# A change to a kernel

A Trainium2 kernel in raw Bass. Each change is traced through the code before it is run; then its result is given, and at the end why.

## The inputs

From the reference program:

~~~python
kernel_name = 'mk_adaln_d1_jaxref_r2_28e614'
~~~

The reference program's inputs, by name, type and shape:

~~~text
L0_attn_u: float32 [4, 1024, 2048]
L0_attn_Lambda_ri: float32 [64, 2]
L0_attn_p_ri: float32 [64, 2]
L0_attn_q_ri: float32 [64, 2]
L0_attn_Vc_ri: float32 [64, 64, 2]
L0_attn_Ct_ri: float32 [1, 64, 2]
L0_attn_Bp: float32 [64, 1]
L0_attn_D: float32 [1]
L0_attn_log_step: float32 [1]
L0_ffn_W: float32 [2048, 2048]
L0_ffn_bias: float32 [2048]
L0_ffn_A: float32 [16, 16, 2048]
L0_ffn_Bf: float32 [16, 2048, 16]
L0_ffn_coeffs: float32 [16]
L0_ffn_scales: float32 [16]
L0_c: float32 [4, 2048]
L0_wmod: float32 [2048, 12288]
~~~

## The kernel

This version passes the check below. Parts that the changes do not touch are left out, as marked.

~~~python
import math
from contextlib import ExitStack
import numpy as np
import concourse.bass as bass
from concourse import mybir
F32 = mybir.dt.float32
F32R = mybir.dt.float32r
ALU = mybir.AluOpType
ACT = mybir.ActivationFunctionType
AX = mybir.AxisListType
P = 128
D = 2048
ROWS = 4096
BATCH = 4
NB = D // P
G = 512
NG = ROWS // G
GPB = NG // BATCH
N_STATE = 64
NMOD = 6
SA, CA, GA, SB, CB, GB, GBIAS = range(NMOD + 1)
# ... lines 22 to 31 left out
def semaphores(nc, ctx, names):
    return {n: ctx.enter_context(nc.semaphore(n)) for n in names.split()}
# ... lines 34 to 46 left out
def over_later_groups(eng, step):
    with eng.Fori(0, (NG - 2) // 2) as i:
        step((2 * i + 1, 1, i))
        step((2 * i + 2, 0, i + 1))
    step((NG - 1, 1, BATCH - 1))
def following(group):
    g, par, b = group
# ... lines 54 to 58 left out
def is_last(group):
    return isinstance(group[0], int) and group[0] == NG - 1
# ... lines 61 to 81 left out
def fold_semaphores(nc, ctx, half):
    names = ("bf_in bf_sc bf_hi_rdy bf_lo_rdy A_hi_rdy A_lo_rdy ps_rdy sum_rdy hi_rdy lo_rdy "
             + " ".join(f"A_in{n}" for n in range(A_RING)) + " " + " ".join(f"W_in{n}" for n in range(W_RING)))
    return {n: ctx.enter_context(nc.semaphore(f"f{half}_{n}")) for n in names.split()}
def load_a(sp, io, L, S, d):
    if d >= A_RING:
        sp.wait_ge(S["A_hi_rdy"], d - A_RING + 1)
        sp.wait_ge(S["A_lo_rdy"], d - A_RING + 1)
    sp.dma_start(L["A"][:, d % A_RING], io["A"][:, d]).then_inc(S[f"A_in{d % A_RING}"], 16)
def load_bf_a(sp, io, L, S, half):
    for d in range(A_RING):
        load_a(sp, io, L, S, d)
    for e in range(ER):
        if e > 0:
            sp.wait_ge(S["bf_lo_rdy"], e)
        sp.dma_start(L["bf"][:], io["bf"][half, :, e, :]).then_inc(S["bf_in"], 16)
def load_w(sp, io, L, S, half, n):
    d, c = divmod(n, 2)
    sp.dma_start(L["W"][n % W_RING][:], io["W"][half, d, :, c * G:(c + 1) * G]).then_inc(S[f"W_in{n % W_RING}"], 16)
def a_high(nc, act, L, S, d):
    act.wait_ge(S[f"A_in{d % A_RING}"], 16 * (d // A_RING + 1))
    if d >= 2:
        act.wait_ge(S["ps_rdy"], 2 * (d - 1))
    nc.scalar.activation(L["A_hi"][:, d % 2], L["A"][:, d % A_RING], ACT.Copy).then_inc(S["A_hi_rdy"], 1)
def a_low(nc, dve, L, S, d):
    dve.wait_ge(S["A_hi_rdy"], d + 1)
    nc.vector.tensor_tensor(L["A_lo"][:, d % 2], L["A"][:, d % A_RING], L["A_hi"][:, d % 2], ALU.subtract
                            ).then_inc(S["A_lo_rdy"], 1)
def bf_high(nc, act, L, S, half):
    for e in range(ER):
        act.wait_ge(S["bf_sc"], e + 1)
        nc.scalar.activation(L["bf_hi"][half][:, e, :], L["bf"][:], ACT.Copy).then_inc(S["bf_hi_rdy"], 1)
def bf_low(nc, dve, L, S, half, fw):
    for e in range(ER):
        dve.wait_ge(S["bf_in"], 16 * (e + 1))
        nc.vector.tensor_scalar(L["bf"][:], L["bf"][:], fw[:, 2, e:e + 1], None, ALU.mult).then_inc(S["bf_sc"], 1)
        dve.wait_ge(S["bf_hi_rdy"], e + 1)
        nc.vector.tensor_tensor(L["bf_lo"][half][:, e, :], L["bf"][:], L["bf_hi"][half][:, e, :], ALU.subtract
# ... lines 120 to 127 stand in the diff
SW = SLICE * P
NW1 = SLICES * NB
W1_RING = 8
W1_SHORT = W1_RING // 2
AHEAD1 = [8, 7, 5]
W2_COLS = 3 * D // 6
W2_RING = 2
TURNS = W2_COLS // 4 // P
NC = 4
CB4 = NB // NC
KH = D // 2
def w1_slot(n):
    slot = n % (W1_RING if n < NW1 // 2 else W1_SHORT)
    if n < NW1 // 2:
        return slot, n // W1_RING + 1
    return slot, NW1 // 2 // W1_RING + (n - NW1 // 2) // W1_SHORT + 1
def phase_a(nc, io, keep):
    modT, S_hi, S_lo, ones, epsc = keep["modT"], keep["S_hi"], keep["S_lo"], keep["ones"], keep["eps"]
    L, F0, fw = keep["L"], keep["F0"], keep["fw"]
    with ExitStack() as ctx:
        sb = lambda n, s, d=F32: ctx.enter_context(nc.sbuf_tensor(n, s, d))
        base = nc.sbuf_base
        sb("a_slab", [P, 168 * KB // 4])
        at = lambda n, kib, s, d=F32: nc.alloc_sbuf_tensor_at(n, s, d, offset=base + int(kib * KB))
        X = [at(f"a_x{n}", 64 * n, [P, NB, G]) for n in range(2)]
        H = at("a_h", 32, [P, NB, G])
        h_hi = at("a_h_hi", 96, [P, NB, G], F32R)
        h_lo = at("a_h_lo", 128, [P, NB, G], F32R)
        w2 = at("a_w2", 160, [P, W2_RING, W2_COLS])
        w1 = [[at(f"a_w1{n}{m}", kib + 2 * (n % W1_SHORT), [P, SW]) for m, kib in enumerate(places)]
              for n in range(W1_RING) for places in [((120, 152, 160), (104, 112, 144))[n // W1_SHORT]]]
        trig = at("k_trig", 64, [P, 2, KH])
# ... lines 160 to 176 left out
        bvec = at("k_b", 138.75, [P, 2])
        V = at("k_V", 138.875, [P, 2, 8])
        pr = at("k_pr", 139, [P, 4, 4])
        vv = at("k_vv", 139.125, [P, 4, 2])
        Z1 = at("k_Z1", 139.25, [P, NB, 2])
        Z2 = at("k_Z2", 139.5, [P, NB, 2])
        Fs = at("k_F", 139.75, [P, 2 * NB])
        K = at("k_K", 140, [P, NB])
        dsb = at("k_D", 140.125, [1, 1])
        acc1 = sb("a_acc1", [P, G])
        acc2 = sb("a_acc2", [P, G])
        sqa = sb("a_sqa", [P, G])
        sq = sb("a_sq", [P, 2, 2, G])
        stat = sb("a_stat", [P, 2, G])
        now = sb("a_now", [P, 2, NB])
        ident = sb("m_ident", [P, P])
        rows = sb("m_rows", [P, SW])
        ct = sb("m_c", [P, NB, BATCH])
        ce = sb("m_ce", [P, NB, BATCH])
        sl = sb("m_silu", [P, NB, BATCH])
        bias = sb("m_bias", [P, NB])
        g1, g2 = (t[:].rearrange("p n b -> p (n b)").rearrange("p (b n) -> p b n", b=BATCH) for t in (ct, ce))
        conv = ctx.enter_context(nc.psum_tensor("a_conv", [P, CONV_BANKS, G], F32))
        mean = ctx.enter_context(nc.psum_tensor("a_mean", [P, G], F32))
        var = ctx.enter_context(nc.psum_tensor("a_var", [P, G], F32))
        mod = ctx.enter_context(nc.psum_tensor("m_mod", [P, SW], F32))
        s = semaphores(nc, ctx, "k_in k_b_ps k_chain k_sq_rdy k_sq2_rdy k_den k_R_rdy "
                                "k_S_ps k_Z k_F_ps k_K_rdy k_KT_ps k_KT_sb k_out k_strip_in k_strip_ps k_hi "
                                "k_S_rdy k_zero_rdy "
                                "m_in m_exp m_chain m_silu_rdy m_w_used m_rows_rdy m_turned m_spread "
                                "m_slice_rdy "
                                "a_x2_out a_stat_out "
# ... lines 209 to 215 stand in the diff
        w2_in = list(semaphores(nc, ctx, " ".join(f"m_w2_in{n}" for n in range(W2_RING))).values())
        block = ctx.enter_context(nc.Block())
        NK_IN, NM_IN = 11, 6
        NP2 = NB // 2
        @block.sync
        def _(sp):
            def load(group, c):
                g, par, _ = group
                sp.dma_start(X[par][:, c * CB4:(c + 1) * CB4, :],
                             of_group(io["x"], g, c * CB4, CB4)).then_inc(x_in[par][c], 16)
            def store(group, c):
                g, par, _ = group
                sp.wait_ge(s["a_x2_rdy"], NB * g + (c + 1) * CB4)
                sp.dma_start(of_group(io["x2"], g, c * CB4, CB4),
                             X[par][:, c * CB4:(c + 1) * CB4, :]).then_inc(s["a_x2_out"], 16)
            def store_stat(g):
                sp.wait_ge(s["a_stat_rdy"], g + 1)
                sp.dma_start(of_group(io["stat"], g, 0, 2), stat[:]).then_inc(s["a_stat_out"], 16)
            def tiles1(r):
                for k in range(NB):
                    n = NB * r + k
                    slot, _ = w1_slot(n)
                    if n >= W1_RING:
                        sp.wait_ge(s["m_w_used"], max(o for o in range(n) if w1_slot(o)[0] == slot) + 1)
                    for m in range(3):
                        sp.dma_start(w1[slot][m][:], io["wmod1"][m, r, k]).then_inc(w1_in[slot], 16)
            def tiles2(g, ks):
                for k in ks:
                    sp.wait_ge(s["m_w_used"], NW1 + NB * (g - 1) + max(k + 1 - W2_RING, 0))
                    sp.dma_start(w2[:, k % W2_RING, :],
                                 io["wmod2"][bass.ds(g - 1, 1), k, :, :].rearrange("g p c -> (g p) c")
                                 ).then_inc(w2_in[k % W2_RING], 16)
            def step(group):
                g = group[0]
                tiles = not is_last(group)
# ... lines 251 to 253 left out
                for c in range(NC):
                    if tiles:
                        tiles2(g, [4 + c])
                    if not is_last(group):
                        if c == 0:
                            sp.wait_ge(s["a_x2_out"], 16 * NC * g + 16)
                            sp.wait_ge(s["a_sum2"], (NB - 1) * (g - 1) + NB - 1)
                        sp.wait_ge(s["a_dev2"], NP2 * (g - 1) + 2 * (c + 1))
# ... lines 262 to 264 left out
                if is_last(group):
                    sp.wait_ge(s["a_lo_rdy"], NB * NG)
                    sp.wait_ge(s["a_x2_out"], 16 * (NC * g + 2))
                    sp.wait_ge(s["a_sum2"], (NB - 1) * g)
                    sp.wait_ge(s["a_dev2"], NP2 * g)
# ... lines 270 to 278 left out
            first = (0, 0, 0)
            for dst, src in ((ct[:], io["cT"]), (ident[:], io["ident"]), (bias[:], io["biasT"]),
                             (ones[:], io["ones"]), (epsc[:], io["eps"]), (fw[:, 0:2, :], io["wsc"])):
                sp.dma_start(dst, src).then_inc(s["m_in"], 16)
            for c in range(NC):
                load(first, c)
# ... lines 285 to 287 left out
            for c in range(NC):
                load(following(first), c)
            tiles1(2)
            store(first, 0)
            tiles1(3)
            for c in range(1, NC):
                store(first, c)
            over_later_groups(sp, step)
            store_stat(NG - 1)
            sp.wait_ge(s["a_x2_out"], 16 * NC * NG)
            sp.wait_ge(s["a_stat_out"], 16 * NG)
            sp.wait_ge(s["k_out"], 32)
        @block.tensor
        def _(pe):
# ... lines 302 to 329 left out
            def tile1(r, k):
# ... lines 331 to 335 left out
                for m in range(3):
                    last = mm(mod[32 * m:32 * m + BATCH, :], sl[:, k, :], w1[slot][m][:],
                              start=(k == 0), stop=(k == NB - 1), tile_position=(0, 32 * m))
                last.then_inc(s["m_w_used"], 1)
            def tile2(g, k):
# ... lines 341 to 344 left out
                for m in range(4):
                    last = mm(mod[32 * m:32 * m + BATCH, 0:q], sl[:, k, :], w2[:, k % W2_RING, m * q:(m + 1) * q],
                              start=(k == 0), stop=(k == NB - 1), tile_position=(0, 32 * m))
                last.then_inc(s["m_w_used"], 1)
            def turn(rounds, n):
                pe.wait_ge(s["m_rows_rdy"], rounds)
                for k in range(n):
                    last = nc.tensor.transpose(mod[:, k * P:(k + 1) * P], rows[:, k * P:(k + 1) * P], ident[:])
                last.then_inc(s["m_turned"], 1)
            def total(out, acc, rdy, value, sem):
                pe.wait_ge(rdy, value)
                mm(out[:], ones[:], acc[:], start=True, stop=True).then_inc(sem, 1)
            def mean1(g):
                if not (isinstance(g, int) and g <= 1):
                    pe.wait_ge(s["a_stat_rdy"], g - 1)
                total(mean, acc1, s["a_sum1"], (NB - 1) * (g + 1), s["a_mean1"])
            def var1(g):
                total(var, sqa, s["a_sqa1"], (NB - 1) * (g + 1), s["a_var1"])
            def mean2(g):
                total(mean, acc2, s["a_sum2"], (NB - 1) * (g + 1), s["a_mean2"])
            def var2(g):
                total(var, sqa, s["a_sqa2"], (NB - 1) * (g + 1), s["a_var2"])
            def unit(g, j, a):
                if a == 0:
                    pe.wait_ge(s["a_hi_rdy"], NB * g + j + 1)
                    pe.wait_ge(s["a_lo_rdy"], NB * g + j + 1)
                    if j >= CONV_BANKS:
                        pe.wait_ge(s["a_x2_rdy"], NB * g + j - CONV_BANKS + 1)
                    elif not (isinstance(g, int) and g == 0):
                        prev = max(n for n in range(NB) if n % CONV_BANKS == j)
                        pe.wait_ge(s["a_x2_rdy"], NB * g - NB + prev + 1)
                out = conv[:, j % CONV_BANKS, :]
                cols = slice((j - a) * P, (j - a + 1) * P)
                mm(out, S_hi[:, cols], h_hi[:, a, :], start=(a == 0), stop=False)
                mm(out, S_hi[:, cols], h_lo[:, a, :], start=False, stop=False)
                last = mm(out, S_lo[:, cols], h_hi[:, a, :], start=False, stop=(a == j))
                if a == j:
                    last.then_inc(s["a_conv_rdy"], 1)
                elif j == NB - 1:
                    last.then_inc(s["a_hl_free"], 1)
            def step(group):
                g = group[0]
                for u, (j, a) in enumerate(UNITS):
                    if u == AT_MEAN2:
                        mean2(g - 1)
                    if u == AT_VAR2:
                        var2(g - 1)
                    if not is_last(group):
                        if u in AT_TILE:
                            tile2(g, AT_TILE.index(u))
                        if u == AT_MEAN1:
                            mean1(g + 1)
                        if u == AT_VAR1:
# ... lines 398 to 403 stand in the diff
            for k in range(NB):
# ... lines 405 to 411 stand in the diff
            turn(1, SLICE)
            for k in range(0, 3):
                tile1(1, k)
            flip_strip()
            for k in range(3, 5):
                tile1(1, k)
            var1(0)
            for k in range(5, AHEAD1[0]):
                tile1(1, k)
            pe.wait_ge(s["k_S_rdy"], 1)
            for r in range(SLICES):
                units = [x for x in UNITS if x[0] // SLICE == r]
                if 0 < r < SLICES - 1:
                    for k in range(AHEAD1[r]):
                        tile1(r + 1, k)
                for n, (j, a) in enumerate(units):
                    if r + 1 < SLICES:
                        first_k = AHEAD1[r]
                        for k in range(first_k, NB):
                            if (k - first_k) * len(units) // (NB - first_k) == n:
                                tile1(r + 1, k)
# ... lines 433 to 439 stand in the diff
                    turn(r + 2, SLICE)
            over_later_groups(pe, step)
            mean2(NG - 1)
            var2(NG - 1)
        @block.vector
        def _(dve):
            v = nc.vector
            mul, add, sub = ALU.mult, ALU.add, ALU.subtract
            done = {"k_chain": 0, "m_chain": 0}
            def link(ins, chain="k_chain"):
                done[chain] += 1
                ins.then_inc(s[chain], 1)
                dve.wait_ge(s[chain], done[chain])
            def two_over_step():
                e = lambda n: ex[:, n:n + 1]
                link(v.tensor_scalar(e(0), scal[:, 0:1], -1.0, None, mul))
                link(v.tensor_scalar(e(1), e(0), 1.0 / LN2, ROUND, mul, add))
                link(v.tensor_scalar(e(1), e(1), -ROUND, None, add))
                link(v.scalar_tensor_tensor(e(2), e(1), -LN2_HI, e(0), mul, add))
                link(v.scalar_tensor_tensor(e(2), e(1), -(LN2 - LN2_HI), e(2), mul, add))
                link(v.tensor_scalar(e(3), e(2), 1.0 / math.factorial(8), 1.0 / math.factorial(7), mul, add))
                for n in range(6, -1, -1):
                    link(v.tensor_scalar(e(3), e(3), e(2), 1.0 / math.factorial(n), mul, add))
                link(v.tensor_scalar(e(1), e(1), 127.0, -126.0, ALU.min, ALU.max))
                link(v.tensor_scalar(e(1), e(1), 127.0, 2.0 ** 23, add, mul))
                link(v.tensor_copy(exi[:], e(1)))
                link(v.tensor_tensor(scal[:, 1:2], e(3), exi[:].bitcast(F32), mul))
                link(v.tensor_scalar(scal[:, 2:3], scal[:, 1:2], 2.0, None, mul))
            def resolvents():
                v.tensor_scalar(scal[:, 3:4], st[:, 1:2], -1.0, None, mul)
                link(v.tensor_scalar(scal[:, 4:5], st[:, 0:1], -1.0, None, mul))
                link(v.tensor_scalar(kt[0][:], trig[:, 1, :], scal[:, 2:3], None, mul))
# ... lines 472 to 474 left out
                link(v.tensor_copy(bvec[:], conv[:, 4, 0:2]))
# ... lines 476 to 483 left out
                link(last)
                v.tensor_tensor(vv[:, :, 0], pr[:, :, 0], pr[:, :, 1], add)
                link(v.tensor_tensor(vv[:, :, 1], pr[:, :, 2], pr[:, :, 3], sub))
# ... lines 487 to 492 left out
                link(v.tensor_tensor(kt[2][:], kt[2][:], kt[3][:], add))
                link(v.reciprocal(kt[3][:], kt[2][:]))
                v.scalar_tensor_tensor(kt[4][:], trig[:, 0, :], scal[:, 4:5], kt[3][:], mul, mul)
                v.tensor_tensor(kt[5][:], kt[1][:], kt[3][:], mul).then_inc(s["k_R_rdy"], 1)
            def frequencies():
                dve.wait_ge(s["k_S_ps"], 1)
                link(v.tensor_copy(S8[:].rearrange("p j n -> p (j n)"), conv[:, 4, 8:8 + P]))
# ... lines 500 to 507 left out
                link(v.tensor_tensor(T(5), i(1), r(2), mul))
                v.tensor_scalar(T(6), T(0), 1.0, None, add)
                v.tensor_tensor(T(7), T(2), T(3), sub)
                link(v.tensor_tensor(T(8), T(4), T(5), add))
# ... lines 512 to 516 left out
                link(v.tensor_tensor(T(14), T(7), T(1), mul))
                v.tensor_tensor(T(15), T(9), T(10), add)
                v.tensor_tensor(T(16), T(11), T(12), add)
                link(v.tensor_tensor(T(17), T(13), T(14), sub))
                link(v.reciprocal(T(18), T(15)))
                link(v.tensor_tensor(T(19), T(18), cospj[:], mul))
                v.tensor_tensor(T(20), T(16), T(19), mul)
                link(v.tensor_tensor(T(21), T(17), T(19), mul))
                v.tensor_tensor(Z1[:, :, 0], r(0), T(20), sub)
                link(v.tensor_tensor(Z1[:, :, 1], i(0), T(21), sub))
                v.tensor_scalar(Z2[:, :, 0], Z1[:, :, 1], -1.0, None, mul)
                v.tensor_copy(Z2[:, :, 1], Z1[:, :, 0]).then_inc(s["k_Z"], 1)
            def kernel_values():
                dve.wait_ge(s["k_F_ps"], 1)
                link(v.tensor_copy(Fs[:], conv[:, 4, 160:160 + 2 * NB]))
                link(v.tensor_tensor(prod[:], unroll[:], Fs[:].unsqueeze(1).broadcast_to([P, NB, 2 * NB]), mul))
                link(v.tensor_reduce(K[:], prod[:], AX.X, add))
# ... lines 534 to 536 left out
            def strip_low():
                dve.wait_ge(s["k_hi"], 1)
                v.tensor_tensor(S_lo[:], conv[:, 0:4, :].rearrange("p b r -> p (b r)"), S_hi[:], sub
                                ).then_inc(s["k_S_rdy"], 1)
            def collect(rounds, used, n, cols):
                dve.wait_ge(s["m_w_used"], used)
                for m in range(n):
                    last = v.tensor_copy(rows[32 * m:32 * m + BATCH, 0:cols], mod[32 * m:32 * m + BATCH, 0:cols])
                last.then_inc(s["m_rows_rdy"], 1)
            def gate(dst, n):
                a, b = g1[:, :, 0:n], g2[:, :, 0:n]
                mlink = lambda ins: link(ins, "m_chain")
# ... lines 549 to 554 left out
            def slice_scalars(r):
                dve.wait_ge(s["m_turned"], r + 1)
                src = mod[:].rearrange("p (n q c) -> p n q c", n=SLICE, q=4)
# ... lines 558 to 565 left out
            def sixth_scalars(group):
                g, par, b = group
                i = b if par == 1 else b - 1
                dve.wait_ge(s["m_turned"], SLICES + g)
                src = mod[:, 0:TURNS * P].rearrange("p (n q c) -> p n q c", n=TURNS, q=4)
                for n in range(TURNS):
                    dst = modT[:, :, bass.DynSlice((3 + i) * NB + (0 if par == 1 else NB // 2) + n, 4, TURNS)]
                    last = v.tensor_scalar(dst, src[:, n, :, 0:BATCH].rearrange("p q b -> p b q"), 1.0, None, mul)
                last.then_inc(s["m_spread"], 1)
            def finish_scalars():
                dve.wait_ge(s["m_spread"], SLICES + 6)
                comp = lambda m: modT[:, :, m * NB:(m + 1) * NB]
                v.tensor_scalar(comp(CB), comp(CB), 1.0, None, add)
                gate(comp(GB), NB)
                v.tensor_tensor(comp(GBIAS), comp(GB), bias[:].unsqueeze(1).broadcast_to([P, BATCH, NB]), mul)
            def pair(t, n):
                return t[:, 2 * n:2 * n + 2, :]
            def twice(row):
                return row.unsqueeze(1).broadcast_to([P, 2, G])
            def epilogue(group, *js):
                g, par, b = group
                for j in js:
                    dve.wait_ge(s["a_conv_rdy"], NB * g + j + 1)
                    x = X[par][:, j, :]
                    v.scalar_tensor_tensor(x, conv[:, j % CONV_BANKS, :], scalar_of(modT, b, GA * NB + j), x,
                                           mul, add).then_inc(s["a_x2_rdy"], 1)
            def add_squares(g, n, rdy, chain):
                dve.wait_ge(rdy, NP2 * g + n + 1)
                t = sq[:, n % 2]
                if n == 0:
                    v.tensor_tensor(sqa[:], t[:, 0, :], t[:, 1, :], add).then_inc(chain, 1)
                    return
                base = (NB - 1) * g + 2 * n - 1
                dve.wait_ge(chain, base)
# ... lines 600 to 616 stand in the diff
                        add_squares(g, n, s["a_sq2_rdy"], s["a_sqa2"])
            def variance1(group, ns):
                g, par, _ = group
                for n in ns:
                    if n == 0:
                        dve.wait_ge(s["a_mean1"], g + 1)
                        if not is_first(group):
                            dve.wait_ge(s["a_lo_rdy"], NB * g)
                    v.tensor_tensor(pair(H, n), pair(X[par], n), twice(mean[:]), sub).then_inc(s["a_dev1"], 1)
                    if n > 0:
# ... lines 627 to 632 stand in the diff
                v.tensor_copy(stat[:, 0, :], mean[:])
                dve.wait_ge(s["a_sd2"], g + 1)
                v.reciprocal(stat[:, 1, :], sqa[:]).then_inc(s["a_stat_rdy"], 1)
            def inverse1(group):
                g = group[0]
                dve.wait_ge(s["a_sd1"], g + 1)
                v.reciprocal(sqa[:], sqa[:]).then_inc(s["a_rstd1"], 1)
                dve.wait_ge(s["a_rstd1"], g + 1)
            def scale1(ns):
                for n in ns:
                    v.tensor_tensor(pair(H, n), pair(H, n), twice(sqa[:]), mul).then_inc(s["a_u1"], 1)
            def step(group):
                g, par, b = group
                prev = (g - 1, 1 - par, None)
                nxt = following(group)
                last = is_last(group)
                E = lambda *js: epilogue(group, *js)
                E(0, 1, 2, 3)
                variance2(prev, range(0, 2))
                E(4)
                variance2(prev, range(2, 4))
                E(5)
                variance2(prev, range(4, 6))
                E(6, 7)
                variance2(prev, range(6, 8))
                E(8)
                finish2(g - 1)
                E(9)
                if last:
                    finish_scalars()
                    E(10)
                    dve.wait_ge(s["m_in"], 16 * NM_IN)
                    link(v.tensor_tensor(fw[:, 2, :], fw[:, 0, :], fw[:, 1, :], mul), "m_chain")
# ... lines 666 to 672 stand in the diff
                variance1(nxt, range(2, 4))
                E(11)
                variance1(nxt, range(4, 7))
                E(12)
                variance1(nxt, range(7, 8))
                E(13)
                inverse1(nxt)
                scale1(range(0, 2))
                collect(SLICES + g, NW1 + NB * g, 4, W2_COLS // 4)
                scale1(range(2, 4))
                E(14)
                scale1(range(4, 6))
                sixth_scalars(group)
                scale1(range(6, 8))
                E(15)
            v.memset(zero[:], 0.0).then_inc(s["k_zero_rdy"], 1)
            link(v.memset(rows[:], 0.0), "m_chain")
            dve.wait_ge(s["m_exp"], 1)
            link(v.tensor_scalar(ce[:], ce[:], 1.0, None, add), "m_chain")
            link(v.reciprocal(ce[:], ce[:]), "m_chain")
            v.tensor_tensor(sl[:], ct[:], ce[:], mul).then_inc(s["m_silu_rdy"], 1)
            dve.wait_ge(s["m_silu_rdy"], 1)
            dve.wait_ge(s["k_in"], 16 * NK_IN)
# ... lines 696 to 707 stand in the diff
            inverse1(first)
            scale1(range(0, 8))
            for r in range(1, SLICES):
                epilogue(first, *range(SLICE * (r - 1), SLICE * r))
                collect(r + 1, NB * (r + 1), 3, SW)
                slice_scalars(r)
            variance1(following(first), range(0, 8))
            epilogue(first, 12)
            inverse1(following(first))
            scale1(range(0, 4))
            epilogue(first, 13)
# ... lines 719 to 725 stand in the diff
            v = nc.gpsimd
            def sum1(group, loads):
                g, par, _ = group
                if not is_first(group):
                    pool.wait_ge(s["a_mean1"], g)
                for n in range(1, NB):
                    if n == 1 or n % CB4 == 0:
                        pool.wait_ge(x_in[par][n // CB4], 16 * loads)
                    if n == 1:
                        v.tensor_tensor(acc1[:], X[par][:, 0, :], X[par][:, 1, :], ALU.add).then_inc(s["a_sum1"], 1)
                    else:
                        pool.wait_ge(s["a_sum1"], (NB - 1) * g + n - 1)
                        v.tensor_tensor(acc1[:], acc1[:], X[par][:, n, :], ALU.add).then_inc(s["a_sum1"], 1)
            def sum2(group, *js):
                g, par, _ = group
                for j in js:
# ... lines 742 to 747 stand in the diff
                        v.tensor_tensor(acc2[:], X[par][:, 0, :], X[par][:, 1, :], ALU.add).then_inc(s["a_sum2"], 1)
                    else:
                        pool.wait_ge(s["a_sum2"], (NB - 1) * g + j - 1)
                        v.tensor_tensor(acc2[:], acc2[:], X[par][:, j, :], ALU.add).then_inc(s["a_sum2"], 1)
            def low(g, blocks):
                for a in blocks:
                    pool.wait_ge(s["a_hi_rdy"], NB * g + a + 1)
                    v.tensor_tensor(h_lo[:, a, :], H[:, a, :], h_hi[:, a, :], ALU.subtract
                                    ).then_inc(s["a_lo_rdy"], 1)
            def step(group):
                g, par, b = group
                sum2(group, *range(0, 6))
                if not is_last(group):
                    sum1(following(group), b + 2 if par == 1 else b + 1)
                sum2(group, *range(6, NB - 1))
                if not is_last(group):
                    low(g + 1, range(0, 8))
                sum2(group, NB - 1)
                if not is_last(group):
                    low(g + 1, range(8, NB))
            first = (0, 0, 0)
            sum1(first, 1)
            for r in range(SLICES):
                low(0, range(SLICE * r, SLICE * (r + 1)))
                if r == SLICES - 2:
                    sum1(following(first), 1)
                if r > 0:
                    sum2(first, *range(SLICE * (r - 1), SLICE * r))
            sum2(first, 12, 13, 14)
            low(1, range(0, 8))
            sum2(first, 15)
            low(1, range(8, NB))
            over_later_groups(pool, step)
        @block.scalar
        def _(act):
            def squares1(g, ns=range(NP2)):
                for n in ns:
                    act.wait_ge(s["a_dev1"], NP2 * g + n + 1)
                    if n >= 2:
                        act.wait_ge(s["a_sqa1"], (NB - 1) * g + 2 * (n - 2) + 1)
                    nc.scalar.activation(sq[:, n % 2], H[:, 2 * n:2 * n + 2, :], ACT.Square).then_inc(s["a_sq1_rdy"], 1)
            def squares2(g):
# ... lines 790 to 798 stand in the diff
                    if a < NB - 1:
                        act.wait_ge(s["a_hl_free"], (NB - 1) * (g - 1) + a + 1)
                    else:
                        act.wait_ge(s["a_conv_rdy"], NB * g)
                nc.scalar.activation(h_hi[:, a, :], H[:, a, :], ACT.Copy).then_inc(s["a_hi_rdy"], 1)
            def split(g, blocks, t):
                for n, a in enumerate(blocks):
                    act.wait_ge(s["a_u1"], NP2 * g + a // 2 + 1)
                    nc.scalar.activation(H[:, a, :], H[:, a, :], ACT.Identity, scale=t[:, CA * NB + a:CA * NB + a + 1],
                                         bias=t[:, SA * NB + a:SA * NB + a + 1]).then_inc(s["a_h_rdy"], 1)
                    if n:
                        high(g, a - 1)
                high(g, blocks[-1])
            def current(group):
                g, _, b = group
                nc.scalar.activation(now[:].rearrange("p m c -> p (m c)"), entry_of(modT, b, 0, 2 * NB), ACT.Copy
                                     ).then_inc(s["a_now_rdy"], 1)
                act.wait_ge(s["a_now_rdy"], g)
            def prepare(group):
                g = group[0]
                squares1(g)
                sigma(s["a_var1"], g, s["a_sd1"])
                current(group)
                split(g, range(NB), now[:].rearrange("p m c -> p (m c)"))
            def step(group):
                g = group[0]
                squares2(g - 1)
                sigma(s["a_var2"], g - 1, s["a_sd2"])
                if not is_last(group):
                    prepare(following(group))
                else:
                    bf_high(nc, act, L, F0, 0)
                    for d in range(2):
                        a_high(nc, act, L, F0, d)
            for dst, src in ((scal[:, 0:1], io["log_step"].to_broadcast([P, 1])), (st[:], io["state"]),
                             (trig[0:64], io["trig"][0].partition_broadcast(64)),
                             (trig[64:128], io["trig"][1].partition_broadcast(64)),
                             (vc[:], io["vcT"]), (bp[:], io["bp"]), (cospj[:], io["cos_pj"]), (idft[:], io["idft"]),
                             (dsb[:], io["dskip"]), (flip[:], io["flip"]), (unroll[:], io["unroll"])):
                act.dma_start(dst, src).then_inc(s["k_in"], 16)
            act.wait_ge(s["m_in"], 16 * NM_IN)
            nc.scalar.activation(ce[:], ct[:], ACT.Exp, scale=-1.0).then_inc(s["m_exp"], 1)
            act.wait_ge(s["k_zero_rdy"], 1)
            act.dma_start(io["kpad"][0:P].rearrange("(a b) -> a b", a=1), zero[:]).then_inc(s["k_out"], 16)
            act.wait_ge(s["k_in"], 16 * NK_IN)
# ... lines 844 to 858 stand in the diff
            act.wait_ge(s["k_S_rdy"], 1)
            for r in range(SLICES):
                act.wait_ge(s["m_slice_rdy"], r + 1)
                if r == SLICES - 1:
                    act.wait_ge(s["m_w_used"], NW1)
                split(0, range(SLICE * r, SLICE * (r + 1)), modT[:, 0, :])
# ... lines 865 to 871 stand in the diff
        sb = lambda n, s, d=F32: ctx.enter_context(nc.sbuf_tensor(n, s, d))
        base = keep["layer_base"]
        at = lambda n, kib, s, d=F32: nc.alloc_sbuf_tensor_at(n, s, d, offset=base + int(kib * KB))
        X2 = at("b_x2", 0, [P, NB, G])
        T = at("b_t", 32, [P, T_RING, G])
        h_hi = at("b_hi", 40, [P, HL_RING, G], F32R)
        h_lo = at("b_lo", 48, [P, HL_RING, G], F32R)
        stat = at("b_stat", 56, [P, GPB, 2, G])
        O = at("b_o", 64, [P, O_RING, G])
        now = sb("b_now", [P, GPB, (NMOD + 1 - SB) * NB])
        L, fw = keep["L"], keep["fw"]
        bf, A_hi, A_lo, A, W = L["bf"], L["A_hi"], L["A_lo"], L["A"], L["W"]
        ps = ctx.enter_context(nc.psum_tensor("l_ps", [P, BANKS, G], F32))
        def by_half(letter, names):
            return [{n: ctx.enter_context(nc.semaphore(f"{letter}{h}_{n}")) for n in names.split()} for h in range(2)]
        FS = [keep["F0"], fold_semaphores(nc, ctx, 1)]
        BS = by_half("b", "now_rdy early_in late_in dev u h_rdy hi_rdy lo_rdy hl_free ps_rdy gated out_rdy "
                          + " ".join(f"stored{n}" for n in range(O_RING))
                          + " " + " ".join(f"stat_in{n}" for n in range(GPB)))
        block = ctx.enter_context(nc.Block())
        feature = lambda half, k: (HB * (1 - half) + k) % NB
        place = lambda half, k: (NH * half + k) % NB
        FIRST = (0, 0, 0)
        @block.sync
        def _(sp):
            def load(half, group, k0, sem, n=NH):
                for k in range(k0, k0 + n, PART):
                    sp.dma_start(X2[:, place(half, k):place(half, k) + PART, :],
                                 of_group(io["x2"], group[0], feature(half, k), PART)).then_inc(sem, 16)
            def load_stat(half, group):
                g, par, _ = group
                sp.dma_start(stat[:, par], of_group(io["stat"], g, 0, 2)).then_inc(BS[half][f"stat_in{par}"], 16)
            def fold(half):
                S = FS[half]
                for d in range(NB):
                    if d >= A_RING:
                        load_a(sp, io, L, S, d)
                    if d == AT_LOAD:
                        sp.wait_ge(S["bf_lo_rdy"], ER)
                        if half > 0:
                            sp.wait_ge(BS[half - 1]["out_rdy"], HB * NG)
# ... lines 913 to 915 left out
                    for c in range(2):
# ... lines 917 to 920 left out
                        elif half == 0:
                            continue
                        elif n < W_RING - O_RING:
                            sp.wait_ge(BS[half - 1]["ps_rdy"], HB * NG)
                        else:
                            sp.wait_ge(BS[half - 1][f"stored{n - (W_RING - O_RING)}"], 16 * NG * (HB // O_RING))
# ... lines 927 to 929 left out
            def step(half, group):
                g, S = group[0], BS[half]
                if not is_last(group):
# ... lines 933 to 935 left out
                elif half == 0:
# ... lines 937 to 942 left out
                if not is_last(group):
# ... lines 944 to 947 left out
            for half in range(2):
                for n in range(O_RING):
                    sp.wait_ge(BS[half][f"stored{n}"], 16 * NG * (HB // O_RING))
        @block.vector
        def _(dve):
            v = nc.vector
            def fold(half):
                S = FS[half]
                if half > 0:
                    bf_low(nc, dve, L, S, half, fw)
                    dve.wait_ge(BS[half - 1]["u"], NB * NG)
# ... lines 959 to 970 left out
            def normalize(half, group, ks):
# ... lines 972 to 974 left out
                for k in ks:
                    n = NB * g + k
                    if k == 0:
                        dve.wait_ge(S[f"stat_in{par}"], 16 * loads)
                        dve.wait_ge(S["early_in"], 16 * (NH // PART) * (g + 1))
                        if is_first(group) and half > 0:
                            dve.wait_ge(BS[half - 1]["lo_rdy"], NB * NG)
# ... lines 982 to 994 left out
        def _(act):
# ... lines 996 to 1007 left out
            def modulate(half, group, k):
# ... lines 1009 to 1017 left out
                nc.scalar.activation(t, t, ACT.Identity, scale=now[:, par, cb:cb + 1],
                                     bias=now[:, par, sbias:sbias + 1]).then_inc(S["h_rdy"], 1)
            def high(half, group, k):
# ... lines 1021 to 1024 left out
                elif k < HL_RING - 1 and not is_first(group):
                    act.wait_ge(S["hl_free"], (NB - 1) * (g - 1) + NB + k - HL_RING + 1)
                elif not is_first(group):
                    act.wait_ge(S["ps_rdy"], HB * g)
                elif k == AHEAD:
# ... lines 1030 to 1035 left out
            def gate(half, group, o):
# ... lines 1037 to 1042 left out
                nc.scalar.activation(O[:, o % O_RING, :], ps[:, o, :], ACT.Identity,
                                     scale=now[:, par, comp(GB) + blk:comp(GB) + blk + 1],
                                     bias=now[:, par, comp(GBIAS) + blk:comp(GBIAS) + blk + 1]
                                     ).then_inc(S["gated"], 1)
            def step(half, group):
                split(half, group, range(AHEAD, NB))
                if not is_last(group):
                    split(half, following(group), range(AHEAD))
                elif half == 0:
                    bf_high(nc, act, L, FS[1], 1)
                    act.wait_ge(BS[half]["u"], NB * NG)
# ... lines 1054 to 1061 left out
        def _(pool):
# ... lines 1063 to 1078 left out
            def step(half, group):
                S = BS[half]
                low(half, group, range(AHEAD, NB))
                if not is_last(group):
# ... lines 1083 to 1091 left out
        def _(pe):
            mm = nc.tensor.matmul
            def fold(half):
# ... lines 1095 to 1097 left out
                for n in range(NT):
# ... lines 1099 to 1104 left out
                    elif half > 0:
                        pe.wait_ge(BS[half - 1]["gated"], HB * (NG - 1) + n + 1)
# ... lines 1107 to 1140 left out
def build(nc, io):
    with ExitStack() as top:
        sb = lambda ctx, n, s, d=F32: ctx.enter_context(nc.sbuf_tensor(n, s, d))
# ... lines 1144 to 1182 left out
def kernel(**inputs):
# ... lines 1184 to 1186 left out
    twice = lambda a: np.concatenate([a, a], axis=0)
# ... lines 1188 to 1190 left out
    arrays = {
        "x": A["attn_u"].reshape(NG, G, NB, P).transpose(0, 3, 2, 1),
        "state": twice(state),
# ... lines 1194 to 1210 left out
    io["out"] = nc.dram_tensor("out", (NG, P, NB, G), F32, kind="ExternalOutput").ap()
    io["x2"] = nc.dram_tensor("x2_scratch", (NG, P, NB, G), F32).ap()
    io["stat"] = nc.dram_tensor("stat_scratch", (NG, P, 2, G), F32).ap()
# ... lines 1214 to 1218 left out
~~~

## The check

Each version is built for the chip and then run in the instruction-level simulator with its race detector on. The run must end, and the outputs must be finite and agree with the reference within bounds. A version can fail by a data race, a semaphore race, a deadlock, NaN or inf, wrong values, a read of memory that it has not written, or a refusal by the build. The simulator fills memory that was never written with NaN and refuses most reads of bytes that still belong to an earlier tile.

## Change 1, to the kernel above

~~~diff
--- before.py
+++ after.py
@@ -120,8 +120,10 @@
                                 ).then_inc(S["bf_lo_rdy"], 1)
 UNITS = [(j, a) for j in range(NB) for a in range(j + 1)]
 NU = len(UNITS)
-AT_MEAN2, AT_VAR2, AT_MEAN1, AT_VAR1 = 14, 52, 66, 106
+AT_MEAN2, AT_VAR2, AT_MEAN1, AT_VAR1 = 14, 52, 70, 105
 AT_TILE = [10 + 13 * k // 2 for k in range(NB)]
+PART_MEAN = 12
+AT_PART_MEAN = 84
 AT_TURN = 122
 SLICES = 4
 SLICE = NB // SLICES
@@ -209,7 +211,7 @@
                                 "a_hi_rdy a_lo_rdy a_hl_free a_conv_rdy a_x2_rdy "
                                 "a_sum1 a_sum2 a_mean1 a_var1 a_mean2 a_var2 "
                                 "a_now_rdy a_dev1 a_sq1_rdy a_sqa1 a_sd1 a_rstd1 a_u1 a_h_rdy "
-                                "a_dev2 a_sq2_rdy a_sqa2 a_sd2 a_stat_rdy")
+                                "a_dev2 a_sq2_rdy a_sqa2 a_sd2 a_stat_rdy a_part_mean a_shift_rdy a_var_rdy")
         x_in = [semaphores(nc, ctx, " ".join(f"a_x_in{n}{c}" for c in range(NC))) for n in range(2)]
         x_in = [list(d.values()) for d in x_in]
         w1_in = list(semaphores(nc, ctx, " ".join(f"m_w1_in{n}" for n in range(W1_RING))).values())
@@ -398,6 +400,8 @@
                             var1(g + 1)
                         if u == AT_TURN:
                             turn(SLICES + g, TURNS)
+                    elif u == AT_PART_MEAN:
+                        total(mod, acc2, s["a_sum2"], (NB - 1) * g + PART_MEAN - 1, s["a_part_mean"])
                     unit(g, j, a)
             state_vectors()
             pe.wait_ge(s["m_silu_rdy"], 1)
@@ -405,7 +409,7 @@
                 tile1(0, k)
                 if k == 6:
                     mean1(0)
-                if k == 12:
+                if k == 8:
                     cauchy_sums()
             inverse_dft()
             turn_k()
@@ -433,7 +437,7 @@
                     else:
                         if n == 2:
                             mean1(1)
-                        if n == 42:
+                        if n == 34:
                             var1(1)
                     unit(0, j, a)
                 if r + 1 < SLICES:
@@ -600,17 +604,17 @@
                 v.tensor_tensor(sqa[:], sqa[:], t[:, 0, :], add).then_inc(chain, 1)
                 dve.wait_ge(chain, base + 1)
                 v.tensor_tensor(sqa[:], sqa[:], t[:, 1, :], add).then_inc(chain, 1)
-            def variance2(group, ns):
+            def variance2(group, ns, centre=mean, rdy="a_mean2"):
                 g, par, _ = group
                 for n in ns:
                     if n == 0:
-                        dve.wait_ge(s["a_mean2"], g + 1)
+                        dve.wait_ge(s[rdy], g + 1 if rdy == "a_mean2" else 1)
                         last1 = min(g + 1, NG - 1) if isinstance(g, int) else g + 1
                         dve.wait_ge(s["a_sqa1"], (NB - 1) * (last1 + 1))
                         dve.wait_ge(s["a_u1"], NP2 * (last1 + 1))
                     if n >= 2:
                         dve.wait_ge(s["a_sqa2"], (NB - 1) * g + 2 * n - 3)
-                    v.tensor_tensor(sq[:, n % 2], pair(X[par], n), twice(mean[:]), sub).then_inc(s["a_dev2"], 1)
+                    v.tensor_tensor(sq[:, n % 2], pair(X[par], n), twice(centre[:]), sub).then_inc(s["a_dev2"], 1)
                     if n > 0:
                         add_squares(g, n - 1, s["a_sq2_rdy"], s["a_sqa2"])
                     if n == NP2 - 1:
@@ -627,6 +631,16 @@
                         add_squares(g, n - 1, s["a_sq1_rdy"], s["a_sqa1"])
                     if n == NP2 - 1:
                         add_squares(g, n, s["a_sq1_rdy"], s["a_sqa1"])
+            def provisional():
+                dve.wait_ge(s["a_mean1"], NG)
+                dve.wait_ge(s["a_part_mean"], 1)
+                v.tensor_scalar(acc1[:], mod[:], NB / PART_MEAN, None, mul).then_inc(s["a_shift_rdy"], 1)
+            def corrected():
+                dve.wait_ge(s["a_mean2"], NG)
+                link(v.tensor_tensor(acc1[:], mean[:], acc1[:], sub), "m_chain")
+                link(v.tensor_tensor(acc1[:], acc1[:], acc1[:], mul), "m_chain")
+                dve.wait_ge(s["a_var2"], NG)
+                v.tensor_tensor(acc1[:], var[:], acc1[:], sub).then_inc(s["a_var_rdy"], 1)
             def finish2(g):
                 if not (isinstance(g, int) and g == 0):
                     dve.wait_ge(s["a_stat_out"], 16 * g)
@@ -666,7 +680,16 @@
                     bf_low(nc, dve, L, F0, 0, fw)
                     for d in range(2):
                         a_low(nc, dve, L, F0, d)
-                    E(11, 12, 13, 14, 15)
+                    E(11)
+                    provisional()
+                    late = lambda ns: variance2(group, ns, acc1, "a_shift_rdy")
+                    late(range(0, 2))
+                    E(12)
+                    late(range(2, 4))
+                    E(13)
+                    late(range(4, 7))
+                    E(14, 15)
+                    late(range(7, 8))
                     return
                 variance1(nxt, range(0, 2))
                 E(10)
@@ -696,12 +719,11 @@
             first = (0, 0, 0)
             two_over_step()
             resolvents()
-            variance1(first, range(0, 2))
+            variance1(first, range(0, 5))
             frequencies()
             kernel_values()
-            variance1(first, range(2, 4))
             collect(1, NB, 3, SW)
-            variance1(first, range(4, 6))
+            variance1(first, range(5, 6))
             slice_scalars(0)
             variance1(first, range(6, 8))
             strip_low()
@@ -719,7 +741,7 @@
             scale1(range(4, 8))
             epilogue(first, 14, 15)
             over_later_groups(dve, step)
-            variance2((NG - 1, 1, None), range(0, 8))
+            corrected()
             finish2(NG - 1)
         @block.gpsimd
         def _(pool):
@@ -742,6 +764,8 @@
                     pool.wait_ge(s["a_x2_rdy"], NB * g + j + 1)
                     if j == 0:
                         continue
+                    if j == PART_MEAN and is_last(group):
+                        pool.wait_ge(s["a_part_mean"], 1)
                     if j == 1:
                         if not is_first(group):
                             pool.wait_ge(s["a_mean2"], g)
@@ -790,9 +814,9 @@
                 for n in range(NP2):
                     act.wait_ge(s["a_dev2"], NP2 * g + n + 1)
                     nc.scalar.activation(sq[:, n % 2], sq[:, n % 2], ACT.Square).then_inc(s["a_sq2_rdy"], 1)
-            def sigma(var_rdy, g, done):
+            def sigma(var_rdy, g, done, source=var):
                 act.wait_ge(var_rdy, g + 1)
-                nc.scalar.activation(sqa[:], var[:], ACT.Sqrt, bias=epsc[:, 0:1]).then_inc(done, 1)
+                nc.scalar.activation(sqa[:], source[:], ACT.Sqrt, bias=epsc[:, 0:1]).then_inc(done, 1)
             def high(g, a):
                 act.wait_ge(s["a_h_rdy"], NB * g + a + 1)
                 if not (isinstance(g, int) and g == 0):
@@ -844,15 +868,14 @@
             nc.scalar.activation(kt[2][:], trig[:, 0, :], ACT.Square, scale=st[:, 0:1]).then_inc(s["k_sq_rdy"], 1)
             act.wait_ge(s["k_den"], 1)
             nc.scalar.activation(kt[3][:], kt[1][:], ACT.Square).then_inc(s["k_sq2_rdy"], 1)
-            squares1(0, range(0, 2))
+            squares1(0, range(0, 5))
             act.wait_ge(s["k_KT_sb"], 1)
             act.dma_start(io["kpad"][P:P + D].rearrange("(a b) -> a b", a=NB), KT[:]).then_inc(s["k_out"], 16)
-            squares1(0, range(2, 4))
             act.wait_ge(s["k_out"], 32)
             src = io["kpad"][1:P + D]
             toeplitz = bass.AP(tensor=src.tensor, offset=src.offset, ap=[[1, P], [1, D]])
             act.dma_start(strip[:], toeplitz).then_inc(s["k_strip_in"], 16)
-            squares1(0, range(4, 8))
+            squares1(0, range(5, 8))
             act.wait_ge(s["k_strip_ps"], 1)
             nc.scalar.activation(S_hi[:], conv[:, 0:4, :].rearrange("p b r -> p (b r)"), ACT.Copy).then_inc(s["k_hi"], 1)
             sigma(s["a_var1"], 0, s["a_sd1"])
@@ -865,7 +888,7 @@
             prepare((1, 1, 0))
             over_later_groups(act, step)
             squares2(NG - 1)
-            sigma(s["a_var2"], NG - 1, s["a_sd2"])
+            sigma(s["a_var_rdy"], 0, s["a_sd2"], acc1)
 def phases_f_b(nc, io, keep):
     modT, W_hi, W_lo = keep["modT"], keep["W_hi"], keep["W_lo"]
     with ExitStack() as ctx:
~~~

### Trace

1. The diff, in order.
   - Constants: `AT_MEAN1, AT_VAR1` go from 66, 106 to 70, 105. New are `PART_MEAN = 12` and `AT_PART_MEAN = 84`.
   - Semaphores: `a_part_mean`, `a_shift_rdy`, `a_var_rdy` are added.
   - PE step: in the last group at u = 84, `total(mod, acc2, ...)` writes PSUM `mod`.
   - PE prologue: `cauchy_sums` moves from k = 12 to 8, and `var1(1)` from n = 42 to 34.
   - `variance2`: gains `centre` and `rdy`.
   - `provisional` and `corrected`: new DVE code on `acc1`, `mod`, `mean`, `var`.
   - DVE last step: `E(11, 12, 13, 14, 15)` is split, with `late(...)` pieces between.
   - DVE prologue: `variance1(first, ...)` is regrouped as 0-4, 5, 6-7.
   - DVE tail: `corrected()` replaces `variance2`.
   - Pool: a wait on `a_part_mean` before j = 12.
   - ACT: `sigma` gains `source`. `squares1(0, ...)` is regrouped as 0-4, 5-7. The final sigma reads `acc1`.

2. Moved PE points. `UNITS` is triangular: j begins at u = j(j+1)/2. u = 70 lies in j = 11 (66..77), and u = 105 is the first unit of j = 14.
   - Does `var1(g+1)` at 105 wait on DVE work that needs j = 14? `variance1(nxt, range(7, 8))` comes after `E(12)` and before `E(13)`, and j = 12 ends at u = 90. No cycle.
   - `mean1(g+1)` at 70 waits `a_stat_rdy` ≥ g from `finish2(g-1)`, which follows `E(8)`; j = 8 ends at u = 44. Closed.

3. Prologue.
   - `variance1(first, range(0, 5))` needs `a_mean1` ≥ 1, issued by PE at k = 6, before `cauchy_sums` at k = 8. `frequencies` follows on DVE, and its wait on `k_S_ps` is met later by PE.
   - Its squares come from ACT `squares1(0, range(0, 5))`, placed before the wait on `k_KT_sb`. That semaphore needs later DVE work, so the order is consistent: DVE pairs 0-4 need ACT squares 0-3 only, and ACT square 4 needs `a_sqa1` for pair 2.
   - `var1(1)` at n = 34 of the last slice is inside j = 14 (27..41). It needs all of `variance1(following(first), ...)`, which on DVE precedes `epilogue(first, 12)` and follows the epilogues of j ≤ 11. No cycle.
   - The `k_` tiles of lines 160-176 are left out, so an overlap of the earlier-written H pairs with them cannot be tested here.

4. The partial sum. `(NB - 1) * g + PART_MEAN - 1` = 105 + 11 = 116. Pool increments `a_sum2` for j = 1..15, so 116 is reached after j = 11, when `acc2` holds 12 blocks.
   - Can Pool change `acc2` while PE reads it? `pool.wait_ge(s["a_part_mean"], 1)` stands before j = 12. Closed.
   - Deadlock? PE at u = 84 is in j = 12. Pool j = 11 needs `E(11)`, which needs j = 11, finished at u = 77. DVE reaches `E(11)` after `bf_low` and `a_low`. Those need ACT's `bf_high` and `a_high`, reached after `var2(6)` at u = 52, and also SP's loads, whose printed waits in the last group's step (`a_lo_rdy` ≥ 128, stored chunks 0 and 1, `a_sum2` ≥ 105, `a_dev2` ≥ 56) concern earlier work. No cycle is seen; lines 270-278 are left out.

5. `mod` as target. Its last reader is `sixth_scalars` of group 6. In the last step `finish_scalars` waits `m_spread` ≥ `SLICES + 6` before `E(10)`. So `a_x2_rdy` of j = 11, then Pool's `a_sum2`, then PE's write come after that read. Width SW = 512 fp32 is one bank, with `start=True` and all 128 partitions. Legal.

6. `provisional` writes `acc1` after `a_mean1` ≥ 8, so PE has finished its last read of `acc1`, and Pool's last `sum1` lies before that. `mod` is the only PSUM operand of that `tensor_scalar`. Value: 12 blocks times 16/12 gives an estimate c of the mean, and E[(x−c)²] − (mean−c)² is the variance, so `corrected` is algebraically right. Each instruction in it has one PSUM tensor, its `acc1` chain is linked, and `sigma` waits `a_var_rdy` ≥ 1 with g = 0. Closed.

7. `late` with group (7, 1, 3). At n = 0 it waits `a_shift_rdy` ≥ 1, which orders `acc1`. `a_sqa1` ≥ 120 and `a_u1` ≥ 64 are reached in the previous step. The square counts: `add_squares(7, 0)` raises `a_sqa2` to 106, and each later pair adds 2. ACT's `squares2(7)` follows `a_high`, whose work DVE has already awaited. No deadlock.

8. What orders the reads of X? The old tail waited `a_mean2` ≥ 8, which through PE and Pool implies `a_x2_rdy` for all 16 blocks. Now the reads are interleaved with the writes `E(j)` on the same engine. The Trainium skill's VectorE page says that the pipeline flush between two Vector instructions does not make a same-engine read-after-write safe, and that a semaphore or an intervening op removes the stale read. Each pair:
   - n = 0..5 reads blocks 0..11. `a_part_mean` implies Pool saw `a_x2_rdy` through j = 11. Ordered.
   - n = 6 reads blocks 12, 13, written by `E(12)` and `E(13)`. Before it, DVE waits `a_sqa2` ≥ 105 + 12 − 3 = 114. That count needs `add_squares(7, 4)`, run during n = 5 and so issued after `E(13)`. VectorE is strict FIFO, so its finish covers `E(13)`. Ordered.
   - n = 7 reads blocks 14, 15, written by `E(14, 15)`. The wait is `a_sqa2` ≥ 105 + 14 − 3 = 116. `add_squares(7, 5)` brings the count to 105 + 1 + 10 = 116, and it runs during n = 6, inside `late(range(4, 7))`, before `E(14, 15)` is issued.

9. Is there some other wait between `E(15)` and the n = 7 subtraction? `E(15)` itself waits `a_conv_rdy` ≥ 128 from PE, before its own write. Of `a_x2_rdy`, unit (15, 0) waits only for j = 10, and its waits on `a_hi_rdy` and `a_lo_rdy` concern the previous step's work, so that chain does not cover `E(14)` either. `late(range(7, 8))` skips the n == 0 waits. DVE never waits `a_x2_rdy` here.
   The instructions are thus `scalar_tensor_tensor` writing `X[1][:, 15, :]` and, immediately after it, `tensor_tensor` reading `pair(X[1], 7)`, blocks 14 and 15, with only an already satisfied wait between. Block 14 has one intervening op and block 15 none. The kernel guards this same hazard elsewhere on DVE with `link` and with `dve.wait_ge(chain, base + 1)` in `add_squares`.

10. Weighing. The tail of block 15 may be read stale, and no edge orders that read after the write on any schedule; a race detector that tracks DVE completion reports it. The remaining new accesses (`mod`, `acc1`, `acc2`, `sq`) are ordered. The forecast is a data race on `X[1]` at pair 7 in the last group's step.

Verdict before the run: it fails with a data race (chance of passing: 8 in 100).

### Result

The version failed with a data race.

~~~text
RaceCondition: Single-core race (core 0)
READ(a_x1_64) without proper synchronization with prior op WRITE(a_x1_64) which is DVE instruction #766, but this READ is only synchronized with DVE instructions through #765.
Prior Instruction I-4768 : DVE TensorScalarPtr wait:S[a_conv_rdy]>=127 out=[dt.float32@a_x1_64_set+7168:[[8192, 128], [1, 512]]] in=[dt.float32@a_conv_set+2048:[[2560, 128], [1, 512]], dt.float32@modT_set+382:[[448, 128], [1, 1]], dt.float32@a_x1_64_set+7168:[[8192, 128], [1, 512]]] op0=AluOpType.mult reverse0=False op1=AluOpType.add reverse1=False apply_transpose=False is_tensor_scalar_addr=False is_scalar_tensor_tensor=True is_tensor_tensor_scan=False negate_second_output=False  update:S[a_x2_rdy]++1
Current Instruction I-4772 : DVE TensorTensor wait:S[a_sqa2]>=116 out=[dt.float32@a_sq_set+1024:[[2048, 128], [1, 1024]]] in=[dt.float32@a_x1_64_set+7168:[[8192, 128], [1, 1024]], dt.float32@a_acc1_set:[[512, 128], [0, 2], [1, 512]]] op=AluOpType.subtract  update:S[a_dev2]++1
~~~

## Why change 1 failed

Another version passed the same check. Against the failing version:

~~~diff
--- before.py
+++ after.py
@@ -614,6 +614,8 @@
                         dve.wait_ge(s["a_u1"], NP2 * (last1 + 1))
                     if n >= 2:
                         dve.wait_ge(s["a_sqa2"], (NB - 1) * g + 2 * n - 3)
+                    if rdy == "a_shift_rdy":
+                        dve.wait_ge(s["a_x2_rdy"], NB * g + 2 * n + 2)
                     v.tensor_tensor(sq[:, n % 2], pair(X[par], n), twice(centre[:]), sub).then_inc(s["a_dev2"], 1)
                     if n > 0:
                         add_squares(g, n - 1, s["a_sq2_rdy"], s["a_sqa2"])
~~~

In the last group the change reads X pair 7 in `late(range(7, 8))`, directly after `E(14, 15)`. I-4768 is E(14): it waits for `a_conv_rdy` >= 7·16 + 14 + 1 = 127 and writes at +7168 = 14·512, block 14. I-4772 is the subtraction for n = 7, over 1024 elements from +7168, blocks 14 and 15.

Its printed wait, `a_sqa2` >= 105 + 14 − 3 = 116, is met by the last add of `add_squares(7, 5)`. That add is issued in `late(range(4, 7))`, just before E(14). This agrees with "only synchronized with DVE instructions through #765" against write #766. E(15) has the same gap, though the message does not name it.

The deciding rule comes from the message and the VectorE page: issue order on VectorE does not secure a read after a write. In the passing kernel the tail `variance2` first waited for `a_mean2` >= 8, which follows through PE and Pool from all sixteen `a_x2_rdy` increments.

The added `dve.wait_ge(s["a_x2_rdy"], NB * g + 2 * n + 2)` asks for 128 at n = 7, so E(15) has completed. It is a real cure.

Harm on a chip is unclear. The page measured a stale tail read by the next op, but an intervening op removed it. E(15) stands between for block 14, and block 15 is read only after 512 other elements.

The trace in hindsight. Steps 8 and 9 decided it: 116 is reached inside `late(range(4, 7))`, before `E(14, 15)`, and nothing later waits for `a_x2_rdy`. One detail is wrong: step 6 says that each instruction in `corrected` has one PSUM tensor, but the middle one multiplies `acc1` by itself and has none, which is harmless. The message names block 14, whereas step 10 puts block 15 foremost; step 9 covers both.

Step 3 left open an overlap of the H pairs with the `k_` tiles, and step 4 rested partly on left-out SP lines. The passing version keeps the regrouping and the new PE point, so both are settled for the simulator. Step 9's use of block 10 needs five conv banks, whose constant is left out; the conv stride of 2560 = 5·512 in the message confirms it.

To carry over. When a reduction over finished data is interleaved with the ops that write that data on VectorE, check for each read which instruction its semaphore count covers. A count raised before the last writes orders nothing after them.
